# A change to a kernel

A Trainium2 kernel in raw Bass for eight cores. Each change is traced through the code before it is run; then its result is given, and at the end why.

## The inputs

From the reference program:

~~~python
kernel_name = 'mk_prb_d2_jaxref_r8_6cacd9'
~~~

The reference program's inputs, by name, type and shape, before any split over the cores:

~~~text
L0_attn_x: float32 [4, 1024, 128]
L0_attn_lambdas: float32 [6, 1, 1, 128]
L0_attn_k_A: float32 [128, 64]
L0_attn_k_B: float32 [64, 128]
L0_attn_g_A: float32 [128, 128]
L0_attn_g_B: float32 [128, 128]
L0_attn_w_A: float32 [128, 64]
L0_attn_w_B: float32 [64, 128]
L0_attn_w_miu: float32 [1, 1, 128]
L0_attn_a_A: float32 [128, 64]
L0_attn_a_B: float32 [64, 128]
L0_attn_a_time: float32 [1, 1, 128]
L0_attn_x_A: float32 [128, 192]
L0_attn_x_B: float32 [6, 32, 128]
L0_attn_x_miu: float32 [1, 1, 128]
L0_attn_x_time: float32 [2, 64]
L0_attn_gn_gamma: float32 [128]
L0_attn_gn_beta: float32 [128]
L0_attn_rW: float32 [128, 128]
L0_attn_kW: float32 [128, 128]
L0_attn_vW: float32 [128, 128]
L0_attn_oW: float32 [128, 128]
L0_ffn_Wr: float32 [128, 8]
L0_ffn_W1: float32 [8, 128, 192]
L0_ffn_W2: float32 [8, 192, 128]
L0_ffn_W3: float32 [8, 128, 192]
L1_attn_Wq: float32 [128, 128]
L1_attn_Wk: float32 [128, 128]
L1_attn_Wv: float32 [128, 128]
L1_attn_Wo: float32 [128, 128]
L1_ffn_shared_w1: float32 [512, 128]
L1_ffn_shared_w2: float32 [128, 512]
L1_ffn_experts_w1: float32 [8, 512, 128]
L1_ffn_experts_w2: float32 [8, 128, 512]
L1_ffn_gate_w: float32 [8, 128]
~~~

## The kernel

This version passes the check below. Parts that the changes do not touch are left out, as marked.

~~~python
from contextlib import ExitStack
import numpy as np
import concourse.bass as bass
from concourse import mybir
ALU = mybir.AluOpType
ACT = mybir.ActivationFunctionType
AX = mybir.AxisListType
F32 = mybir.dt.float32
F32R = mybir.dt.float32r
BF16 = mybir.dt.bfloat16
I32 = mybir.dt.int32
U32 = mybir.dt.uint32
NCORES = 8
P = 128
NC = 8
NB = NC // 2
TOK = NB * P
FIRST = NB - 1
NFULL = NC - FIRST
FTOK = NFULL * P
LN_EPS = 1e-5
NG = 6
MIXK = 32
LORA = 64
NH = 2
HS = P // NH
NU = NH * NC
GN_EPS = 1e-5 * NH
LEVELS = [1, 2, 4, 8, 16, 32, 64]
HALF = P // 2
MASKED_LEVELS = 5
NE = 8
HID0 = 192
K0 = NE * HID0 // P
PAIR_TILES = 2 * HID0 // P
H1 = 16
D1 = P // H1
WIN = 64
QUAD = 4
VW = D1 + 1
HPG = 32 // D1
NDUOS = NB * H1 // (2 * QUAD)
DUOS = H1 // (2 * QUAD)
MASKED = -1.0e30
NF = NE + 1
K1 = 4
PACKS = {
# ... lines 48 to 54 left out
MIX_A, MIX_B = "wkva", "rg"
WARM = [8, 4]
XD_ON_DVE = [(0, "w"), (0, "v")]
G_NO = {g: n for n, g in enumerate("rwkvag")}
ENDS = [(0, 3), (3, NFULL)]
PARTS = [(0, 3), (3, NFULL)]
PAST_GROUPS = {f"p{h}": [(c, h) for c in range(FIRST)] for h in range(NH)}
FULL_GROUPS = {**{f"c{FIRST}{h}": [(FIRST, h)] for h in range(NH)},
               **{f"c{c}{h}": [(c, h), (c + 1, h)] for h in range(NH) for c in range(NB, NC, 2)}}
GROUPS = {**PAST_GROUPS, **FULL_GROUPS}
TILE_GROUPS = [[g for g in GROUPS if GROUPS[g][0][0] < NB], [g for g in GROUPS if GROUPS[g][0][0] >= NB]]
HEAD_PAIRS = [[tuple(g for g in GROUPS if GROUPS[g][0][0] == c) for c in (0, FIRST)], [tuple(g for g in GROUPS if GROUPS[g][0][0] == c) for c in range(NB, NC, 2)]]
UNIT = {pair: u for u, pair in enumerate(pair for g in GROUPS.values() for pair in g)}
def turned(T):
    return [(u, 1 if u < len(PAST_GROUPS) * FIRST else 3) for u in range(8 * T, 8 * T + 8)]
def units(group):
    first = UNIT[GROUPS[group][0]]
    return slice(first, first + len(GROUPS[group]))
SPLIT_FROM = 3
AHEAD = 2
def split_no(kind, k):
    return 2 * (k - SPLIT_FROM) + (kind == "gate")
KEPT_PARTS = [(0, 0), (0, 1), (1, 0)]
PAUSE = {"rest": 24}
def cost(step):
    kind, arg = step[0], step[1:]
# ... lines 81 to 93 left out
def weave(*lists):
    spread = []
    for i, steps in enumerate(lists):
        steps = [s if isinstance(s, list) else [s] for s in steps]
        spans = [sum(PAUSE[s[0]] if s[0] in PAUSE else cost(s) for s in group) for group in steps]
        for n, group in enumerate(steps):
            spread.append(((sum(spans[:n]) + spans[n] / 2) / sum(spans), i, group))
    return [s for _, _, group in sorted(spread, key=lambda x: x[:2]) for s in group]
def schedule():
# ... lines 103 to 113 left out
        for ahead, part in ((AHEAD + 1, "w_hi"), (AHEAD, "w_lo")):
# ... lines 115 to 119 left out
    def filler(n):
        taken = []
        while n:
            taken.append(fill.pop(0))
            n -= taken[-1][0] not in ("w_hi", "w_lo")
        return taken
    def inverse(T):
        return [("inv", T, n, k) for n in LEVELS[1:] for k in "VD"]
    def levels(T):
        s = []
        for L in LEVELS:
            if L == LEVELS[0]:
                for pair in HEAD_PAIRS[T]:
                    s += [[("lev", 0, pair), ("keep", 0, pair)]] if pair[0] in FULL_GROUPS else []
            one, two = HEAD_PAIRS[T]
            s += [[("lev", L, one), ("keep", L, one), ("lev", L, two), ("grow", L, T), ("keep", L, two)], ("rest", L, T)]
        return s
# ... lines 137 to 160 left out
    s += [("X", NB), *filler(1), ("U", NB), *filler(1), ("S", NB), ("Y", NB),
          ("X", NB + 1), *filler(1), ("U", NB + 1), *filler(1), ("S", NB + 1), *filler(len(fill)), ("Y", NB + 1), ("gn", 0),
          ("X", NB + 2), ("gn_root", 0), later[0], ("U", NB + 2), ("gn_scale", 0), ("S", NB + 2), ("Y", NB + 2),
          ("X", NB + 3), ("f1", 0, 0), ("f1", 0, 1), ("zT", 0), ("U", NB + 3), ("o", 0), ("ln1", 0), ("ln1_root", 0),
          ("Y", NB + 3), ("ln1_norm", 0), ("gn", 1), later[1], ("x1T", 0), ("gn_root", 1), ("gn_scale", 1), ("qk", 0)]
    assert not fill
    att = [("sc", 0)]
    for n in range(NDUOS):
        att += [("pt", n), ("sc", n + 1), ("av", n)] if n < NDUOS - 1 else [("pt", n), ("av", n)]
    own_att = [att[:3 * NDUOS // 2], att[3 * NDUOS // 2:]]
    ends = {0: [("v", 0)], 1: [("zT", 1)], 2: [("logit1", 0), ("o", 1)], 3: [("ln1", 1)], 4: [("route1", 0)], 5: [("ln1_norm", 1)],
            7: [("x1T", 1)], 8: [("qk", 1)], 10: [("v", 1)], 12: [("logit1", 1)], 13: [("route1", 1)]}
    last = [("ctx", 1), ("cT", 1), ("o1", 1)]
    pairs = NF * K1 // 2
    sums = []
    for p in range(2):
        for j in range(pairs + (1 - p)):
            if j < pairs:
                s.append(("h1", p, j))
# ... lines 180 to 189 left out
                sums.append(("sum1", p, j // 2 - 1))
            if p == 0 and j % 2 == 0:
                s += ends.get(j, [])
            if (p, j) == (0, 5):
                s.append(("ln1_root", 1))
            if own_att[0] or p and own_att[1]:
                s.append(own_att[0 if own_att[0] else 1].pop(0))
            elif p and last and (last[0][0] != "o1" or j % 2 == 0):
                s.append(last.pop(0))
            if (p, j) == (0, pairs):
                s.append(("ctx", 0))
            if (p, j) == (1, 0):
                s += [("y1", 0, NF - 1), ("cT", 0)]
                sums.append(("sum1", 0, NF - 1))
            if not p or j < pairs - 4:
                s, sums = s + sums, []
            if (p, j) == (1, 1):
# ... lines 207 to 211 left out
    return s
def own_chunks(p):
    lo, hi = PARTS[p]
    return max(lo - 1, 0), hi - 1
def turn1(kind, p, n):
    return p * (NF if kind == "y1" else NF * K1 // 2) + n
def banks_of(step):
    kind, arg = step[0], step[1:]
# ... lines 220 to 251 left out
        return [f"{g}_{arg[0]}" for g in ("q1", "k1")]
    if kind == "v":
        return [f"{g}_{arg[0]}" for g in ("v1", "v1p")]
    if kind in ("sc", "pt"):
        return [f"{kind}{arg[0]}_{i}" for i in range(2)]
    if kind == "av":
        return [f"av{p}" for p in range(2) if arg[0] == DUOS * own_chunks(p)[0]]
    if kind in ("h1", "y1"):
        return [f"{kind}_{turn1(*step)}"]
    return []
QK_BANKS = {"q1_0": 0, "k1_0": 1}
SECOND_BANKS = {"v1_0": 2, "v1p_0": 3, "zT_1": 4, "logit1_0": 2, "o_1": 2, "x1T_1": 3, "q1_1": 3, "k1_1": 2, "v1_1": 2, "v1p_1": 3, "logit1_1": 2,
                "cT_0": 3, "o1_0": 2, "cT_1": 0, "o1_1": 1}
def psum_plan(steps):
    plan, turn, second = [], 0, False
    for step in steps:
        second = second or step[0] == "h1"
        for name in banks_of(step):
            if name.startswith("sc"):
                bank = int(name[-1])
            elif name.startswith("pt"):
                bank = 2 + int(name[-1])
            elif name.startswith("av"):
                bank = 4
            elif name.startswith("h1_"):
                bank = 5 + int(name[3:]) % 2
            elif name.startswith("y1_"):
                bank = 7
            elif second:
                bank = SECOND_BANKS[name]
            elif name in QK_BANKS:
                bank = QK_BANKS[name]
            else:
                bank = turn % 8
                turn += 1
            plan.append((name, bank))
    return plan
def build(nc, io, out):
    steps = schedule()
    plan = psum_plan(steps)
    bank_of, turn_of, turns, fill_of, fills_of = {}, {}, [0] * 8, {}, [0] * 8
    for name, b in plan:
        bank_of[name], turn_of[name], fill_of[name] = b, turns[b], fills_of[b]
        turns[b] += 1
        fills_of[b] += not name.startswith("av")
    with ExitStack() as ctx:
        def sb(name, shape, dt=F32):
            return ctx.enter_context(nc.sbuf_tensor(name, shape, dt))
        def sem(name):
            return ctx.enter_context(nc.semaphore(name))
        banks = [ctx.enter_context(nc.psum_tensor(f"bank{b}", [P, 512], F32)) for b in range(8)]
        bank_filled = [sem(f"bank_filled{b}") for b in range(8)]
        bank_taken = [sem(f"bank_taken{b}") for b in range(8)]
        def bank(name):
            return banks[bank_of[name]]
        def wait_free(eng, name):
            if turn_of[name]:
                eng.wait_ge(bank_taken[bank_of[name]], turn_of[name])
        def is_filled(name):
            return bank_filled[bank_of[name]], fill_of[name] + 1
        def is_taken(name):
            return bank_taken[bank_of[name]], turn_of[name] + 1
        def fills(name):
            return bank_filled[bank_of[name]], 1
        def takes(name):
            return bank_taken[bank_of[name]], 1
        def region(name, cols):
            whole, used = sb(name, [P, cols]), [0]
            def cut(*shape, rows=P):
                n = int(np.prod(shape))
                v = whole[0:rows, used[0]:used[0] + n]
                used[0] += n
                assert used[0] <= cols, (name, used[0], cols)
                if len(shape) == 2:
                    v = v.rearrange("p (a b) -> p a b", a=shape[0])
                if len(shape) == 3:
                    v = v.rearrange("p (a b c) -> p a b c", a=shape[0], b=shape[1])
                return v
# ... lines 330 to 372 left out
        norm = sb("norm", [P, NC])
        norm_inv = sb("norm_inv", [P, NC])
        bonus = sb("bonus", [P, NH * NFULL])
        hid_whole = sb("hid", [P, 2 * K1 * TOK])
        hid = hid_whole[:].rearrange("p (i k t) -> p i k t", i=2, k=K1)
        hid1 = hid_whole[:].rearrange("p (i k t) -> p i k t", i=4, k=K1)
        act0 = sb("act0", [P, 2, TOK])
        logits = sb("logits", [P, NFULL, NE])
        top = sb("top", [P, NFULL, 8])
        top_at = sb("top_at", [P, NFULL, 8], U32)
        top_atf = sb("top_atf", [P, NFULL, 8])
        top_gap = sb("top_gap", [P, NFULL])
        top_exp = sb("top_exp", [P, NFULL])
# ... lines 386 to 402 left out
        def chain_view(*shape):
            nonlocal at
            n = int(np.prod(shape))
            v = mix_tensor[:, at:at + n].rearrange("p (a b) -> p a b", a=shape[0])
            at += n
            assert at <= sum(sizes)
            return v
        k_tok, b_tok = chain_view(NC, P), chain_view(NC, P)
        inv = chain_view(NU // 2, HALF)
        X, U = chain_view(NU, HS), chain_view(NU, HS)
# ... lines 413 to 418 left out
        def F1_of(n0, n1):
            n, whole = K1 * P, mix_tensor if n0 < F1_first else xd_tensor
            first = 0 if n0 < F1_first else F1_first
            return whole[:, (n0 - first) * n:(n1 - first) * n]
# ... lines 423 to 430 left out
        A = cut(NU, 4, P)
        A_tensor, at1 = A.tensor, 0
        def layer1_view(*shape):
            nonlocal at1
            n = int(np.prod(shape))
            v = A_tensor[:, at1:at1 + n]
            at1 += n
            assert at1 <= NU * 4 * P
            if len(shape) == 2:
                v = v.rearrange("p (a b) -> p a b", a=shape[0])
            if len(shape) == 3:
                v = v.rearrange("p (a b c) -> p a b c", a=shape[0], b=shape[1])
            return v
# ... lines 444 to 449 left out
        ctx1 = layer1_view(NB, P)
        cT = layer1_view(TOK)
        acc1 = layer1_view(NB, P)
        prob_inv = layer1_view(NB, H1)
# ... lines 454 to 462 left out
        def made(name, k):
            assert k >= 1
            if name not in counts:
                counts[name] = sem(name)
            return counts[name], k
        def makes(name):
            if name not in counts:
                counts[name] = sem(name)
            counted[name] = counted.get(name, 0) + 1
            return counts[name], 1
        def settle(eng):
            eng.sem_inc(settled, 1)
        def cols(b, n=P):
            return slice(b * n, (b + 1) * n)
        def rows(h):
            return slice(h * HS, (h + 1) * HS)
        def tile_cols(T):
            return slice(T * TOK, (T + 1) * TOK)
        def full_cols(T):
            return slice(0, P) if T == 0 else slice(P, FTOK)
        def full_as_window(T):
            return slice(FIRST * P, NB * P) if T == 0 else slice(TOK, 2 * TOK)
        def halves_decay(L, T):
            d = (decay[:] if L == 1 else block_decay[L][:])[:, T * TOK // L:(T + 1) * TOK // L]
            return d.rearrange("p (g h) -> p g h", h=2)
        def halves(t, L):
            return t.rearrange("p (g h t) -> p g h t", h=2, t=L)
        def first(t, L):
            return t.rearrange("p s (g h t) -> p s g h t", h=2, t=L)[:, :, :, 0, :]
        def second(t, L):
            return t.rearrange("p s (g h t) -> p s g h t", h=2, t=L)[:, :, :, 1, :]
        act_half, act_used_by, before = {}, {}, [None, None]
# ... lines 495 to 500 left out
        def key_cols(p):
            b0, b1 = own_chunks(p)
            return (WIN + b0 * P if p else 0), WIN + b1 * P
        def gn_apply(eng, p):
            lo, hi = ENDS[p]
            us, n = slice(2 * lo, 2 * hi), 2 * (hi - lo)
            eng.tensor_tensor(y[:, us], y[:, us], gn_mom[:, us, 0:1].broadcast_to([P, n, HS]), ALU.subtract).then_inc(*makes("y_step"))
        def gn_scale(eng, p):
            lo, hi = ENDS[p]
            us, n = slice(2 * lo, 2 * hi), 2 * (hi - lo)
            eng.wait_ge(*made("gn_scale", p + 1))
            eng.wait_ge(*made("y_step", 3 * p + 1))
            eng.tensor_tensor(y[:, us], y[:, us], gn_rstd[:, us].unsqueeze(2).broadcast_to([P, n, HS]), ALU.mult).then_inc(*makes("y_step"))
            eng.wait_ge(*made("y_step", 3 * p + 2))
            ym = y[:, us].rearrange("p (b h) d -> p b (h d)", h=NH)
            eng.wait_ge(*made("z_add_step", 4))
            eng.tensor_tensor(ym, ym, g_tok[:, lo:hi, :], ALU.mult).then_inc(*makes("y_step"))
            eng.wait_ge(*made("y_step", 3 * p + 3))
            eng.tensor_tensor(ym, ym, z_add[:, lo:hi, :], ALU.add).then_inc(*makes("z_ready"))
        def own_half(h):
            return rows(h), cols(h, HALF)
        W_SLOTS = W_parts.shape[1]
# ... lines 523 to 525 left out
        def _(sp):
# ... lines 527 to 541 left out
            for p, last in ((0, "o1_0"), (1, f"y1_{turn1('y1', 1, NF - 1)}")):
                b = slice(*own_chunks(p))
                sp.wait_ge(*is_taken(last))
                sp.dma_start(out_chunks[:, b, :], acc1[:, b, :]).then_inc(out_done, 16)
            sp.wait_ge(out_done, 32)
        @block.gpsimd
        def _(pool):
            n = 0
            def link(ins):
                nonlocal n
                n += 1
                ins.then_inc(const_step, 1)
                pool.wait_ge(const_step, n)
# ... lines 555 to 569 left out
            for m, L in enumerate(LEVELS):
                G = P // (2 * L)
# ... lines 572 to 576 left out
            def second_half_masks():
                for h in range(2):
                    r, at = own_half(h)
                    link(pool.tensor_copy(own_mask[r], level_mask[r, 0:len(LEVELS) - 1, cols(h, HALF // 2)]))
                    link(pool.tensor_copy(own_ident[r], ident[r, at]))
                for m, L in enumerate(LEVELS[:MASKED_LEVELS]):
                    G, v = P // (2 * L), late_mask[:, m, :].rearrange("p (g t) -> p g t", t=L)
                    link(pool.memset(v, 1.0))
                    link(pool.affine_select(out=v, in_=v, compare_op=ALU.is_ge, fill=0.0, base=-L,
                                            pattern=[[-2 * L, G], [0, L]], channel_multiplier=1))
                    link(pool.affine_select(out=v, in_=v, compare_op=ALU.is_ge, fill=0.0, base=2 * L - 1,
                                            pattern=[[2 * L, G], [0, L]], channel_multiplier=-1))
# ... lines 589 to 610 left out
            def step(kind, *arg):
# ... lines 612 to 624 left out
                if kind == "normb":
                    T = arg[0]
# ... lines 627 to 648 left out
                if kind == "grow":
                    L, T = arg
# ... lines 651 to 656 left out
                    G, F = TOK // (2 * L), P // (2 * L)
# ... lines 658 to 667 left out
                if kind == "bonus":
# ... lines 669 to 673 left out
                    pool.tensor_tensor(z_add.rearrange("p b (h n) -> p (b h) n", h=NH), v_tok[:, FIRST:NC, :].rearrange("p b (h n) -> p (b h) n", h=NH),
                                       bonus[:].unsqueeze(2).broadcast_to([P, NH * NFULL, HS]), ALU.mult).then_inc(*makes("z_add_step"))
                    pool.wait_ge(*made("z_add_step", 1))
                    pool.tensor_tensor(z_add, z_add, W["beta"].unsqueeze(1).broadcast_to([P, NFULL, P]), ALU.add).then_inc(*makes("z_add_step"))
                    pool.wait_ge(*made("z_add_step", 2))
                    pool.tensor_tensor(z_add, z_add, g_tok[:], ALU.mult).then_inc(*makes("z_add_step"))
                    pool.wait_ge(*made("z_add_step", 3))
                    pool.tensor_tensor(g_tok[:], g_tok[:], W["gamma"].unsqueeze(1).broadcast_to([P, NFULL, P]), ALU.mult).then_inc(*makes("z_add_step"))
                    attention_constants()
                if kind == "gn_scale" and arg[0] == len(ENDS) - 1:
# ... lines 684 to 688 left out
                if kind == "f1":
                    e, n = turn1("y1", *arg), arg[1]
                    pool.wait_ge(F1_in[max(i for i, s in enumerate(F1_stretches) if s[0] <= n)], 16)
                    if e >= 2:
                        pool.wait_ge(*is_filled(f"h1_{(e - 2) * K1 // 2 + 1}"))
                    pool.wait_ge(*is_filled(split_names[-1]))
                    hi, lo = F1_parts[:, e % 2, 0, :], F1_parts[:, e % 2, 1, :]
# ... lines 696 to 698 left out
                if kind == "qk" and arg[0] == 0:
                    pool.wait_ge(*is_filled("q1_0"))
                    for v in (v1, v1p):
                        pool.memset(v.rearrange("p b h d -> p (b h) d")[:, :, D1:VW], 1.0).then_inc(*makes("ones_ready"))
                if kind == "inv0":
                    T = arg[0]
# ... lines 705 to 718 left out
        def _(act):
            act.wait_ge(front_consts, 1)
            def bring(function):
                act.activation(table_bait[:], ident[:, 0:1], function)
            bring(ACT.Sqrt)
            def copy(dst, src, name):
                act.wait_ge(*is_filled(name))
                act.activation(dst, src, ACT.Copy).then_inc(*takes(name))
# ... lines 727 to 739 left out
            def step(kind, *arg):
                if kind == "x_parts":
                    act.wait_ge(*is_taken("xnT1"))
                    act.activation(x0_parts[:, 0, :], xnT[:, 1 + TOK:1 + 2 * TOK], ACT.Copy).then_inc(*makes("x0_rounded"))
                if kind == "w_hi":
                    which, k = arg
# ... lines 746 to 750 left out
                if kind == "stats":
                    T = arg[0]
                    act.wait_ge(*made("norm_var0", T + 1))
                    act.activation(rstd[:, NB * T:NB * T + NB], rstd[:, NB * T:NB * T + NB], ACT.Sqrt).then_inc(*makes("norm_root0"))
                if kind == "xnT":
                    T = arg[0]
                    copy(xnT[:, 1 + T * TOK:1 + (T + 1) * TOK], bank(f"xnT{T}")[:], f"xnT{T}")
                if kind == "mix":
                    T = arg[0]
                    n = full_cols(T)
                    act.wait_ge(*is_filled(f"mixA{T}"))
                    act.activation(mixA[:, tile_cols(T)], bank(f"mixA{T}")[:], ACT.Tanh).then_inc(*takes(f"mixA{T}"))
                    act.wait_ge(*is_filled(f"mixB{T}"))
                    act.activation(mixB[:, n], bank(f"mixB{T}")[0:2 * MIXK, 0:n.stop - n.start], ACT.Tanh).then_inc(*takes(f"mixB{T}"))
                if kind in ("route0", "route1"):
                    L, p, (b0, b1) = kind[-1], *((arg[0], own_chunks(arg[0])) if arg else (0, (0, NFULL)))
                    act.wait_ge(*made("gap_ready" + L, p + 1))
                    act.activation(top_exp[:, b0:b1], top_gap[:, b0:b1], ACT.Exp).then_inc(*makes("top_exp" + L))
                if kind == "low":
# ... lines 770 to 772 left out
                    act.wait_ge(*is_filled(f"low{T}{g}"))
                    act.activation(low[g][:, at], bank(f"low{T}{g}")[0:m, 0:n], ACT.Copy if g == "a" else ACT.Tanh).then_inc(*takes(f"low{T}{g}"))
                if kind == "proj":
                    T, g = arg
# ... lines 777 to 793 left out
                if kind == "norm":
                    T = arg[0]
# ... lines 796 to 799 left out
                if kind == "normb":
                    T = arg[0]
                    act.wait_ge(*is_taken(f"normb{T}"))
                    act.activation(ra[:, 1, tile_cols(T)], kn[:, tile_cols(T)], ACT.Copy, scale=-1.0).then_inc(*makes("ra_ready"))
                if kind == "keep" and arg[0] == 0:
                    for g in arg[1]:
# ... lines 806 to 824 left out
                if kind == "turn":
                    T = arg[0]
# ... lines 827 to 833 left out
                if kind == "tok":
                    T = arg[0]
# ... lines 836 to 846 left out
                if kind in ("hid", "hid3"):
# ... lines 848 to 850 left out
                    if act_used_by[name]:
                        act.wait_ge(*is_taken(act_used_by[name]))
                    act.activation(act0[:, act_half[name], :], bank(name)[:], ACT.Silu).then_inc(*takes(name))
                if kind == "gn" and arg[0] == 0:
                    bring(ACT.Sqrt)
# ... lines 856 to 894 left out
                if kind == "sc":
# ... lines 896 to 898 left out
                    for i in range(2):
                        act.wait_ge(*made("neg_max_ready", 2 * n + i + 1))
                        if n >= 2:
                            act.wait_ge(*is_filled(f"pt{n - 2}_{i}"))
                        for u in range(QUAD):
                            ins = act.activation(prob[:, n % 2, i, cols(u)], bank(f"sc{n}_{i}")[:, cols(u)], ACT.Exp, bias=neg_max[:, n % 2, i, u:u + 1])
                        ins.then_inc(*takes(f"sc{n}_{i}"))
                if kind == "h1":
                    i = turn1(kind, *arg)
                    act.wait_ge(*is_filled(f"h1_{i}"))
                    if i >= 2:
                        act.wait_ge(*is_taken(f"h1_{i - 2}"))
                    act.activation(act0[:, i % 2, :], bank(f"h1_{i}")[:], ACT.Tanh, scale=0.5).then_inc(*makes("tanh_done"))
                if kind == "cT":
                    b0, b1 = own_chunks(arg[0])
                    copy(cT[:, b0 * P:b1 * P], bank(f"cT_{arg[0]}")[:, 0:(b1 - b0) * P], f"cT_{arg[0]}")
            for s in steps:
                step(*s)
        @block.vector
        def _(dve):
            dve.wait_ge(front_consts, 1)
            def norm_stats(layer, src, lo, hi):
                for b in range(lo, hi):
                    dve.bn_stats(stats[:, b, :], src(b)).then_inc(*makes(f"norm_stats{layer}"))
                for b in range(lo, hi):
                    dve.wait_ge(*made(f"norm_stats{layer}", b + 1))
                    settle(dve)
                    dve.bn_aggr(moments[:, b, :], stats[:, b, :]).then_inc(*makes(f"norm_moments{layer}"))
                dve.wait_ge(*made(f"norm_moments{layer}", hi))
                dve.tensor_scalar(rstd[:, lo:hi], moments[:, lo:hi, 1], LN_EPS, None, ALU.add).then_inc(*makes(f"norm_var{layer}"))
            def norm_apply(layer, src, dst, lo, hi, turn, ready):
                dve.wait_ge(*made(f"norm_root{layer}", turn))
                dve.reciprocal(rstd[:, lo:hi], rstd[:, lo:hi]).then_inc(*makes(f"norm_rstd{layer}"))
                dve.wait_ge(*made(f"norm_rstd{layer}", turn))
                for b in range(lo, hi):
                    dve.tensor_scalar(dst(b), src(b), moments[:, b, 0:1], rstd[:, b:b + 1], ALU.subtract, ALU.mult).then_inc(*makes(ready))
# ... lines 935 to 1002 left out
            def step(kind, *arg):
                if kind == "x_parts":
                    dve.wait_ge(*made("x0_rounded", 1))
                    dve.tensor_tensor(x0_parts[:, 1, :], xnT[:, 1 + TOK:1 + 2 * TOK], x0_parts[:, 0, :], ALU.subtract).then_inc(*makes("x0_split"))
                if kind == "stats":
                    T = arg[0]
                    dve.wait_ge(x_in[T], 16)
                    norm_stats(0, lambda b: x_tile[:, b, :], NB * T, NB * T + NB)
                if kind == "xnT":
                    T = arg[0]
# ... lines 1013 to 1015 left out
                if kind == "mixin":
                    T = arg[0]
# ... lines 1018 to 1020 left out
                    dve.wait_ge(*is_taken(f"xnT{T}"))
                    dve.tensor_tensor(dx[:, at], xnT[:, T * TOK:(T + 1) * TOK], xnT[:, now], ALU.subtract).then_inc(*makes("dx_ready"))
                    dve.wait_ge(*made("dx_ready", T + 1))
                    dve.scalar_tensor_tensor(out=xm[:, at], in0=dx[:, at], scalar=W["x_miu"], in1=xnT[:, now],
# ... lines 1025 to 1033 left out
                if kind == "miu":
# ... lines 1035 to 1039 left out
                    if (T, g) in XD_ON_DVE:
                        dve.wait_ge(*is_taken(f"miu{T}{g}"))
                        dve.tensor_tensor(dst, dst, xnT[:, 1 + T * TOK:1 + (T + 1) * TOK], ALU.add).then_inc(*makes(f"xd_{g}{T}"))
                if kind == "miu3":
                    g = arg[0]
# ... lines 1045 to 1047 left out
                if kind == "proj" and arg[1] == "w":
                    T = arg[0]
                    dve.wait_ge(*is_taken(f"w{T}"))
                    dve.tensor_scalar(decay[:, tile_cols(T)], decay[:, tile_cols(T)], 2.0 ** -115, float(np.exp(-0.5)), ALU.max, ALU.mult).then_inc(*makes("decay_ready"))
                if kind == "norm":
                    T = arg[0]
# ... lines 1054 to 1059 left out
                    dve.tensor_tensor(kn[:, tile_cols(T)].rearrange("p (b t) -> p b t", b=NB), ident[:].unsqueeze(1).broadcast_to([P, NB, P]),
                                      norm_inv[:, b].unsqueeze(2).broadcast_to([P, NB, P]), ALU.mult).then_inc(*makes("norm_diag_ready"))
                if kind == "normb":
                    T = arg[0]
# ... lines 1064 to 1077 left out
                if kind == "grow":
                    L, T = arg
# ... lines 1080 to 1086 left out
                    v = bk[:, :, tile_cols(T)].rearrange("p s (g h t) -> p s g h t", h=2, t=L)[:, :, :, 0, :]
                    dve.tensor_tensor(v, v, dv[:, :, 1:2].unsqueeze(1).broadcast_to([P, 2, G, L]), ALU.mult).then_inc(*makes(f"grown{T}"))
                if kind == "inv0":
                    T = arg[0]
# ... lines 1091 to 1097 left out
                    for h, v in enumerate(odd):
                        r, at = own_half(h)
                        a = A[r, us, 3, at].rearrange("p u (g h) -> p u g h", h=2)[:, :, :, 1]
                        dve.tensor_tensor(v, a, own_mask[r, 0, :].unsqueeze(1).broadcast_to([HALF, 8, HALF // 2]), ALU.mult).then_inc(*makes("inv_base"))
                    i = own_ident[:].rearrange("p (g h) -> p g h", h=2)[:, :, 1].unsqueeze(1).broadcast_to([P, 8, HALF // 2])
                    dve.wait_ge(*made("inv_base", 2 * T + 2))
# ... lines 1104 to 1231 left out
                if kind == "sc":
                    n = arg[0]
                    for i in range(2):
                        dve.wait_ge(*is_filled(f"sc{n}_{i}"))
                        if n >= 2:
                            dve.wait_ge(*is_taken(f"sc{n - 2}_{i}"))
                        dve.tensor_reduce(neg_max[:, n % 2, i, :], bank(f"sc{n}_{i}")[:].rearrange("p (u s) -> p u s", u=QUAD),
                                          AX.X, ALU.max, negate=True).then_inc(*makes("neg_max_ready"))
                if kind == "pt":
# ... lines 1241 to 1243 left out
                    if n >= 2:
                        dve.wait_ge(*made("av_done", n - 1))
                    for i in range(2):
                        dve.wait_ge(*is_filled(f"pt{n}_{i}"))
                        dve.tensor_copy(pT[:, n % 2, i, :], bank(f"pt{n}_{i}")[:]).then_inc(*takes(f"pt{n}_{i}"))
                if kind == "hid1":
                    p, j = arg
                    i, e = turn1(kind, *arg), turn1("y1", p, j // 2)
                    dve.wait_ge(*made("tanh_done", i + 1))
                    dve.wait_ge(*is_filled(f"y1_{e - 4}" if e >= 4 else f"y0_{NE - 1}_1"))
                    dve.scalar_tensor_tensor(out=hid1[:, e % 4, 2 * (j % 2):2 * (j % 2) + 2, :].rearrange("p k t -> p (k t)"),
                                             in0=act0[:, i % 2, :], scalar=1.0,
                                             in1=bank(f"h1_{i}")[:], op0=ALU.add, op1=ALU.mult).then_inc(*takes(f"h1_{i}"))
                if kind == "sum1":
                    p, n = arg
                    e = turn1("y1", *arg)
                    b0, b1 = own_chunks(p)
                    dve.wait_ge(*is_filled(f"y1_{e}"))
# ... lines 1262 to 1268 left out
                    dve.wait_ge(*made("comb_ready1", p + 1))
                    for b in range(b0, b1):
                        ins = dve.scalar_tensor_tensor(out=acc1[:, b, :], in0=bank(f"y1_{e}")[:, cols(b - b0)],
                                                       scalar=comb[1][:, b, n - 1:n], in1=acc1[:, b, :], op0=ALU.mult, op1=ALU.add)
                    ins.then_inc(*takes(f"y1_{e}"))
                if kind == "ctx":
                    p = arg[0]
                    b0, b1 = own_chunks(p)
                    av = bank(f"av{p}")[:, 0:(b1 - b0) * H1 * VW].rearrange("p (h d) -> p h d", d=VW)
                    inv_sum = prob_inv[:, b0:b1, :].rearrange("p b h -> p (b h)").unsqueeze(2)
                    dve.wait_ge(*made("av_done", DUOS * b1))
                    dve.reciprocal(inv_sum, av[:, :, D1:VW]).then_inc(*makes("prob_inv_ready"))
                    dve.wait_ge(*made("prob_inv_ready", p + 1))
                    dve.tensor_tensor(ctx1[:, b0:b1, :].rearrange("p b (h d) -> p (b h) d", d=D1), av[:, :, 0:D1],
                                      inv_sum.broadcast_to([P, (b1 - b0) * H1, D1]), ALU.mult).then_inc(*takes(f"av{p}"))
                if kind == "o1":
                    p = arg[0]
                    b0, b1 = own_chunks(p)
                    dve.wait_ge(*is_filled(f"o1_{p}"))
                    dve.wait_ge(*is_taken(f"y1_{turn1('y1', p, o1_after[p])}"))
                    dve.tensor_tensor(acc1[:, b0:b1, :], acc1[:, b0:b1, :], bank(f"o1_{p}")[:, 0:(b1 - b0) * P].rearrange("p (b d) -> p b d", b=b1 - b0),
# ... lines 1290 to 1293 left out
        def _(pe):
            pe.wait_ge(front_consts, 1)
            def mm(dst, lhsT, rhs, start=True, stop=True, onto=False):
                return pe.matmul(dst, lhsT, rhs, start=start, stop=stop, skip_group_check=onto)
            def keep_warm(n):
                for _ in range(n):
                    mm(banks[7][:, 0:P], ident[:], ident[:])
            def warm_wait(n):
                wait_free(pe, f"y1_{turn1('y1', 0, 0)}")
                keep_warm(n)
            keep_warm(WARM[0])
            def step(kind, *arg):
                if kind == "xnT":
                    T = arg[0]
# ... lines 1308 to 1312 left out
                if kind == "mix":
                    T = arg[0]
# ... lines 1315 to 1373 left out
                if kind == "norm":
                    T = arg[0]
# ... lines 1376 to 1381 left out
                if kind == "normb":
                    T = arg[0]
# ... lines 1384 to 1386 left out
                if kind == "lev":
                    L, pair = arg
                    T = 0 if pair[0] in TILE_GROUPS[0] else 1
# ... lines 1390 to 1413 left out
                if kind == "turn":
                    T = arg[0]
# ... lines 1416 to 1456 left out
                if kind == "tok":
                    T = arg[0]
# ... lines 1459 to 1511 left out
                if kind in ("hid", "gate"):
# ... lines 1513 to 1516 left out
                    if k < SPLIT_FROM:
                        mm(bank(name)[:], w[:, cols(k)], xnT[:, 1 + TOK:1 + 2 * TOK]).then_inc(*fills(name))
                        return
                    i = split_no(kind, k)
# ... lines 1521 to 1539 left out
                    def product(odd, i, k, lo, hi, **flags):
                        tile0 = PAIR_TILES * pairs[i]
                        lhsT = hid3[lo:hi, tile0 + k, :] if of_past else hid[lo:hi, arg[0] % 2, k, cols(2 * half + i)]
                        return mm(bank(names[odd])[:, cols(i)], lhsT, W2[lo:hi, tile0 + k, :], onto=True, **flags)
# ... lines 1544 to 1586 left out
                if kind == "qk":
# ... lines 1588 to 1594 left out
                    wait_free(pe, f"q1_{p}")
                    mm(bank(f"q1_{p}")[:, 0:(b1 - b0) * P], W["Wq"], x1nT[:, WIN + b0 * P:WIN + b1 * P]).then_inc(*fills(f"q1_{p}"))
                    wait_free(pe, f"k1_{p}")
                    mm(bank(f"k1_{p}")[:, 0:k1 - k0], W["Wk"], x1nT[:, k0:k1]).then_inc(*fills(f"k1_{p}"))
# ... lines 1599 to 1606 left out
                if kind == "sc":
                    n = arg[0]
                    b, part = n // DUOS, 0 if n // DUOS < own_chunks(0)[1] else 1
                    pe.wait_ge(*is_taken(f"k1_{part}"))
                    pe.wait_ge(*is_taken(f"q1_{part}"))
                    pe.wait_ge(*made("attention_consts", 1))
                    mask = key_mask_first if b == 0 else key_mask
                    for i in range(2):
                        wait_free(pe, f"sc{n}_{i}")
                        mm(bank(f"sc{n}_{i}")[:], fold[:], mask[:].rearrange("p w s -> p (w s)").unsqueeze(1).broadcast_to([P, 2, 2 * P]))
                    for u in range(QUAD):
                        p, w = u // 2, u % 2
                        for i in range(2):
# ... lines 1620 to 1622 left out
                            if u == QUAD - 1:
                                ins.then_inc(*fills(f"sc{n}_{i}"))
                if kind == "pt":
                    n = arg[0]
                    if n == 0:
                        warm_wait(5)
                    for i in range(2):
                        pe.wait_ge(*is_taken(f"sc{n}_{i}"))
                        wait_free(pe, f"pt{n}_{i}")
                        for u in range(QUAD):
                            ins = pe.transpose(bank(f"pt{n}_{i}")[:, cols(u)], prob[:, n % 2, i, cols(u)], ident[:])
                        ins.then_inc(*fills(f"pt{n}_{i}"))
                if kind == "av":
                    n = arg[0]
                    b, part = n // DUOS, 0 if n // DUOS < own_chunks(0)[1] else 1
                    b0 = own_chunks(part)[0]
                    if n == DUOS * b0:
                        wait_free(pe, f"av{part}")
                        pe.wait_ge(*made("ones_ready", 2))
                    pe.wait_ge(*is_taken(f"v1p_{part}"))
                    for i in range(2):
                        pe.wait_ge(*is_taken(f"pt{n}_{i}"))
                        for p in range(2):
                            for j in range(2):
                                head = QUAD * (2 * (n % DUOS) + i) + 2 * p + j
                                for w, values in ((0, v1p), (1, v1)):
                                    turned_p = pT[:, n % 2, i, cols(2 * p + w)]
                                    ins = mm(bank(f"av{part}")[cols(w, WIN), cols(H1 * (b - b0) + head, VW)], turned_p[:, cols(j, WIN)], values[:, b, head, :])
                    ins.then_inc(*makes("av_done"))
                if kind == "h1":
                    p, j = arg
                    b0, b1 = own_chunks(p)
                    n, name = (b1 - b0) * P, f"h1_{turn1(kind, *arg)}"
                    e = turn1("y1", p, j // 2)
# ... lines 1657 to 1666 left out
                if kind == "y1":
# ... lines 1668 to 1670 left out
                    pe.wait_ge(F2_in, 16)
                    pe.wait_ge(*is_taken(f"h1_{turn1('h1', p, 2 * n + 1)}"))
                    wait_free(pe, f"y1_{e}")
                    for b in range(b1 - b0):
                        for k in range(K1):
                            ins = mm(bank(f"y1_{e}")[:, cols(b)], hid1[:, e % 4, k, cols(b)], F2[:, K1 * n + k, :],
                                     start=k == 0, stop=k == K1 - 1)
                    ins.then_inc(*fills(f"y1_{e}"))
                if kind == "cT":
                    p = arg[0]
                    b0, b1 = own_chunks(p)
                    pe.wait_ge(*is_taken(f"av{p}"))
                    wait_free(pe, f"cT_{p}")
                    for b in range(b0, b1):
                        ins = pe.transpose(bank(f"cT_{p}")[:, cols(b - b0)], ctx1[:, b, :], ident[:])
                    ins.then_inc(*fills(f"cT_{p}"))
                if kind == "o1":
                    p = arg[0]
# ... lines 1689 to 1696 left out
def kernel(**inputs):
# ... lines 1698 to 1706 left out
    def own_rows(g):
        group = MIX_A if g in MIX_A else MIX_B
        i, m = group.index(g), mixes.index(G_NO[g])
        wide = np.zeros((len(group) * MIXK, P), np.float32)
        wide[i * MIXK:(i + 1) * MIXK] = x_B[m * MIXK:(m + 1) * MIXK]
        return wide
# ... lines 1713 to 1720 left out
    def packed(name, **more):
        got = {**named, **more}
        return np.concatenate([np.concatenate([got[k], np.zeros((P - r, n), np.float32)]) if r < P else got[k]
                               for k, r, n in PACKS[name]], axis=1)
# ... lines 1725 to 1733 left out
    for core in range(NCORES):
# ... lines 1735 to 1740 left out
    io = {n.removeprefix("in_"): nc.dram_tensor(n, v.shape, mybir.dt.from_np(v.dtype), kind="ExternalInput").ap()
          for n, v in maps[0].items()}
    out = nc.dram_tensor("out", (TOK, P), F32, kind="ExternalOutput").ap()
# ... lines 1744 to 1747 left out
~~~

## The check

Each version is built for the chip and then run in the instruction-level simulator with its race detector on. The run must end, and the outputs must be finite and agree with the reference within bounds. A version can fail by a data race, a semaphore race, a deadlock, NaN or inf, wrong values, a read of memory that it has not written, or a refusal by the build. The simulator fills memory that was never written with NaN and refuses most reads of bytes that still belong to an earlier tile.

## Change 1, to the kernel above

~~~diff
--- before.py
+++ after.py
@@ -164,13 +164,13 @@
           ("X", NB + 3), ("f1", 0, 0), ("f1", 0, 1), ("zT", 0), ("U", NB + 3), ("o", 0), ("ln1", 0), ("ln1_root", 0),
           ("Y", NB + 3), ("ln1_norm", 0), ("gn", 1), later[1], ("x1T", 0), ("gn_root", 1), ("gn_scale", 1), ("qk", 0)]
     assert not fill
-    att = [("sc", 0)]
+    att = [[("sc", 0)]]
     for n in range(NDUOS):
-        att += [("pt", n), ("sc", n + 1), ("av", n)] if n < NDUOS - 1 else [("pt", n), ("av", n)]
+        att += [[("pt", n)], [("sc", n + 1)], [("av", n), ("ctx", n)]] if n < NDUOS - 1 else [[("pt", n)], [("av", n), ("ctx", n)]]
     own_att = [att[:3 * NDUOS // 2], att[3 * NDUOS // 2:]]
     ends = {0: [("v", 0)], 1: [("zT", 1)], 2: [("logit1", 0), ("o", 1)], 3: [("ln1", 1)], 4: [("route1", 0)], 5: [("ln1_norm", 1)],
             7: [("x1T", 1)], 8: [("qk", 1)], 10: [("v", 1)], 12: [("logit1", 1)], 13: [("route1", 1)]}
-    last = [("ctx", 1), ("cT", 1), ("o1", 1)]
+    last = [("cT", 1), ("o1", 1)]
     pairs = NF * K1 // 2
     sums = []
     for p in range(2):
@@ -193,11 +193,9 @@
             if (p, j) == (0, 5):
                 s.append(("ln1_root", 1))
             if own_att[0] or p and own_att[1]:
-                s.append(own_att[0 if own_att[0] else 1].pop(0))
+                s += own_att[0 if own_att[0] else 1].pop(0)
             elif p and last and (last[0][0] != "o1" or j % 2 == 0):
                 s.append(last.pop(0))
-            if (p, j) == (0, pairs):
-                s.append(("ctx", 0))
             if (p, j) == (1, 0):
                 s += [("y1", 0, NF - 1), ("cT", 0)]
                 sums.append(("sum1", 0, NF - 1))
@@ -255,12 +253,12 @@
     if kind in ("sc", "pt"):
         return [f"{kind}{arg[0]}_{i}" for i in range(2)]
     if kind == "av":
-        return [f"av{p}" for p in range(2) if arg[0] == DUOS * own_chunks(p)[0]]
+        return [f"av{arg[0]}"]
     if kind in ("h1", "y1"):
         return [f"{kind}_{turn1(*step)}"]
     return []
 QK_BANKS = {"q1_0": 0, "k1_0": 1}
-SECOND_BANKS = {"v1_0": 2, "v1p_0": 3, "zT_1": 4, "logit1_0": 2, "o_1": 2, "x1T_1": 3, "q1_1": 3, "k1_1": 2, "v1_1": 2, "v1p_1": 3, "logit1_1": 2,
+SECOND_BANKS = {"v1_0": 2, "v1p_0": 3, "zT_1": 3, "logit1_0": 2, "o_1": 2, "x1T_1": 3, "q1_1": 3, "k1_1": 2, "v1_1": 2, "v1p_1": 3, "logit1_1": 2,
                 "cT_0": 3, "o1_0": 2, "cT_1": 0, "o1_1": 1}
 def psum_plan(steps):
     plan, turn, second = [], 0, False
@@ -272,9 +270,9 @@
             elif name.startswith("pt"):
                 bank = 2 + int(name[-1])
             elif name.startswith("av"):
-                bank = 4
+                bank = 2
             elif name.startswith("h1_"):
-                bank = 5 + int(name[3:]) % 2
+                bank = 4 + int(name[3:]) % 3
             elif name.startswith("y1_"):
                 bank = 7
             elif second:
@@ -376,7 +374,7 @@
         hid_whole = sb("hid", [P, 2 * K1 * TOK])
         hid = hid_whole[:].rearrange("p (i k t) -> p i k t", i=2, k=K1)
         hid1 = hid_whole[:].rearrange("p (i k t) -> p i k t", i=4, k=K1)
-        act0 = sb("act0", [P, 2, TOK])
+        act0 = sb("act0", [P, 3, TOK])
         logits = sb("logits", [P, NFULL, NE])
         top = sb("top", [P, NFULL, 8])
         top_at = sb("top_at", [P, NFULL, 8], U32)
@@ -906,9 +904,9 @@
                 if kind == "h1":
                     i = turn1(kind, *arg)
                     act.wait_ge(*is_filled(f"h1_{i}"))
-                    if i >= 2:
-                        act.wait_ge(*is_taken(f"h1_{i - 2}"))
-                    act.activation(act0[:, i % 2, :], bank(f"h1_{i}")[:], ACT.Tanh, scale=0.5).then_inc(*makes("tanh_done"))
+                    if i >= 3:
+                        act.wait_ge(*is_taken(f"h1_{i - 3}"))
+                    act.activation(act0[:, i % 3, :], bank(f"h1_{i}")[:], ACT.Tanh, scale=0.5).then_inc(*makes("tanh_done"))
                 if kind == "cT":
                     b0, b1 = own_chunks(arg[0])
                     copy(cT[:, b0 * P:b1 * P], bank(f"cT_{arg[0]}")[:, 0:(b1 - b0) * P], f"cT_{arg[0]}")
@@ -1252,7 +1250,7 @@
                     dve.wait_ge(*made("tanh_done", i + 1))
                     dve.wait_ge(*is_filled(f"y1_{e - 4}" if e >= 4 else f"y0_{NE - 1}_1"))
                     dve.scalar_tensor_tensor(out=hid1[:, e % 4, 2 * (j % 2):2 * (j % 2) + 2, :].rearrange("p k t -> p (k t)"),
-                                             in0=act0[:, i % 2, :], scalar=1.0,
+                                             in0=act0[:, i % 3, :], scalar=1.0,
                                              in1=bank(f"h1_{i}")[:], op0=ALU.add, op1=ALU.mult).then_inc(*takes(f"h1_{i}"))
                 if kind == "sum1":
                     p, n = arg
@@ -1272,15 +1270,15 @@
                                                        scalar=comb[1][:, b, n - 1:n], in1=acc1[:, b, :], op0=ALU.mult, op1=ALU.add)
                     ins.then_inc(*takes(f"y1_{e}"))
                 if kind == "ctx":
-                    p = arg[0]
-                    b0, b1 = own_chunks(p)
-                    av = bank(f"av{p}")[:, 0:(b1 - b0) * H1 * VW].rearrange("p (h d) -> p h d", d=VW)
-                    inv_sum = prob_inv[:, b0:b1, :].rearrange("p b h -> p (b h)").unsqueeze(2)
-                    dve.wait_ge(*made("av_done", DUOS * b1))
+                    n, heads = arg[0], 2 * QUAD
+                    b, d = n // DUOS, n % DUOS
+                    av = bank(f"av{n}")[:, 0:heads * VW].rearrange("p (h d) -> p h d", d=VW)
+                    inv_sum = prob_inv[:, b, cols(d, heads)].unsqueeze(2)
+                    dve.wait_ge(*made("av_done", n + 1))
                     dve.reciprocal(inv_sum, av[:, :, D1:VW]).then_inc(*makes("prob_inv_ready"))
-                    dve.wait_ge(*made("prob_inv_ready", p + 1))
-                    dve.tensor_tensor(ctx1[:, b0:b1, :].rearrange("p b (h d) -> p (b h) d", d=D1), av[:, :, 0:D1],
-                                      inv_sum.broadcast_to([P, (b1 - b0) * H1, D1]), ALU.mult).then_inc(*takes(f"av{p}"))
+                    dve.wait_ge(*made("prob_inv_ready", n + 1))
+                    dve.tensor_tensor(ctx1[:, b, cols(d, heads * D1)].rearrange("p (h d) -> p h d", d=D1), av[:, :, 0:D1],
+                                      inv_sum.broadcast_to([P, heads, D1]), ALU.mult).then_inc(*takes(f"av{n}"))
                 if kind == "o1":
                     p = arg[0]
                     b0, b1 = own_chunks(p)
@@ -1635,19 +1633,19 @@
                 if kind == "av":
                     n = arg[0]
                     b, part = n // DUOS, 0 if n // DUOS < own_chunks(0)[1] else 1
-                    b0 = own_chunks(part)[0]
-                    if n == DUOS * b0:
-                        wait_free(pe, f"av{part}")
+                    wait_free(pe, f"av{n}")
+                    if n == 0:
                         pe.wait_ge(*made("ones_ready", 2))
                     pe.wait_ge(*is_taken(f"v1p_{part}"))
                     for i in range(2):
                         pe.wait_ge(*is_taken(f"pt{n}_{i}"))
                         for p in range(2):
                             for j in range(2):
-                                head = QUAD * (2 * (n % DUOS) + i) + 2 * p + j
+                                own_head = QUAD * i + 2 * p + j
+                                head = 2 * QUAD * (n % DUOS) + own_head
                                 for w, values in ((0, v1p), (1, v1)):
                                     turned_p = pT[:, n % 2, i, cols(2 * p + w)]
-                                    ins = mm(bank(f"av{part}")[cols(w, WIN), cols(H1 * (b - b0) + head, VW)], turned_p[:, cols(j, WIN)], values[:, b, head, :])
+                                    ins = mm(bank(f"av{n}")[cols(w, WIN), cols(own_head, VW)], turned_p[:, cols(j, WIN)], values[:, b, head, :])
                     ins.then_inc(*makes("av_done"))
                 if kind == "h1":
                     p, j = arg
@@ -1679,7 +1677,7 @@
                 if kind == "cT":
                     p = arg[0]
                     b0, b1 = own_chunks(p)
-                    pe.wait_ge(*is_taken(f"av{p}"))
+                    pe.wait_ge(*is_taken(f"av{DUOS * b1 - 1}"))
                     wait_free(pe, f"cT_{p}")
                     for b in range(b0, b1):
                         ins = pe.transpose(bank(f"cT_{p}")[:, cols(b - b0)], ctx1[:, b, :], ident[:])
~~~

### Trace

1. The hunks in order.
 - `schedule`: `att` becomes a list of groups. `("ctx", n)` follows each `("av", n)`, `last` loses `("ctx", 1)`, the pop becomes `s +=`, and the `(0, pairs)` ctx goes.
 - `banks_of`: each `av` step names its own `av{n}`.
 - `SECOND_BANKS`: `zT_1` moves from bank 4 to 3. `psum_plan`: `av*` moves from bank 4 to 2, and `h1_*` from banks 5-6 to 4-6.
 - `act0`: 2 slots become 3. The ACT `h1` and DVE `hid1` steps index `i % 3`, and the reuse wait looks back 3.
 - DVE `ctx`: one duo at a time, 8 heads, with `prob_inv`, `ctx1`, `av_done` and `prob_inv_ready`.
 - PE `av`: `wait_free` for each n, columns by `own_head`. PE `cT`: waits on `av{DUOS * b1 - 1}`.

2. Constants. NB=4, H1=16, QUAD=4, so NDUOS=8 and DUOS=2. `own_chunks(0)`=(0,2), `own_chunks(1)`=(2,4). D1=8, VW=9, pairs=18.

3. Group list. `att` has 1+7*3+2 = 24 groups and `own_att` cuts at 12. First half: sc0 | pt0 sc1 av0 | pt1 sc2 av1 | pt2 sc3 av2 | pt3 sc4, popped at (0,0) to (0,11). Second half: av3 | pt4 sc5 av4 | ... | pt7, av7, popped at (1,0) to (1,11). The old flat list had 24 entries too, so every position stays. `last` gives cT 1 at (1,12). At (1,13) o1 fails `j % 2 == 0`, so it goes at (1,14), its old place.

4. Does cT 0 still follow its ctx? At (1,0) the pop adds av3, ctx3, then `s += [("y1", 0, NF - 1), ("cT", 0)]`. PE waits `is_taken("av3")`, and ctx3 is earlier on DVE. For cT 1 the name is av7, and ctx7 comes at (1,11). Both close.

5. Counters on bank 2. The plan gives `av{n}` a turn but no fill (`fills_of[b] += not name.startswith("av")`). PE increments `av_done` for av, never `bank_filled`, and DVE increments `takes(f"av{n}")`. So each turn has one take and each non-av turn one fill. `turn_of` for av0 counts pt0_0, logit1_0 and o_1. Can takes from ACT and DVE swap? Each printed fill waits for all earlier turns through `wait_free`, so two takes on one bank are never pending together.

6. First trips on bank 2. (0,0): v1_0. (0,1): pt0_0. (0,2): logit1_0, o_1. (0,3): av0, ctx0. (0,4): pt1_0. PE av0 waits for every earlier take; DVE copies pt0_0 at (0,1) and `is_taken("pt0_0")` is also waited. If o_1 is released in its own step, that is at (0,2), and the even-key `ends` entries come before the attention pop (the odd-key lines are left out). ctx0 waits `av_done` >= 1, reads bank 2, takes it, and pt1_0 waits for that take. PE write and DVE read cannot meet in the bank.

7. Middle trip. (0,8): qk 1 with k1_1 in bank 2, sc3; (0,9): av2, ctx2; (0,10): v1_1 in bank 2, then pt3_0; (0,12): logit1_1; (1,0): av3, ctx3. The `av_done` wait is 3 for ctx2 and 4 for ctx3. All waits point to earlier steps, since each engine walks the same list. Last trip: av7 waits for pt7, ctx7 for 8, and cT_1 is in bank 0, whose sc7_0 was taken by the ACT exp.

8. Can ctx n on DVE lock PE out? PE before av3 at (1,0) has h1_18, which needs h1_15 taken in bank 4 (15%3=0, 18%3=0), a hid1 earlier on DVE. av n needs both `pt{n}` takes, which DVE issued before ctx n. The later `pt` copy waits `av_done` n-1, already past. No cycle in the printed order. The exact hid1 lag sits in left-out lines of `schedule`; three banks instead of two loosen it.

9. Contents of av. For i, p, j the `own_head` = 4i+2p+j runs 0..7, and `head` = 8*(n%2)+`own_head` equals the old head. Output columns 9*own_head reach 72, within 512. Partitions are w*64 to w*64+64. Each matmul has start and stop, and none accumulates, so the `has_written` clearing of a bank described on the Trainium skill's PSUM page changes no data here. The 16 regions per partition half pair are disjoint where they must be and all of columns 0..71 on 128 partitions is written before ctx reads `0:heads * VW` = 72.

10. Contents of ctx. `b = n // 2`, `d = n % 2`. `prob_inv[:, b, cols(d, 8)]` covers 0:8 or 8:16. `ctx1[:, b, cols(d, 64)]` covers 0:64 or 64:128, rearranged as 8 by 8. Over n=0..7 this fills all four chunks. The reciprocal's result is waited on with `prob_inv_ready` n+1, one increment per ctx, 8 in all. The tensor_tensor has one PSUM input and one SBUF input, which the skill's PSUM page allows for VectorE.

11. `ctx1` and `prob_inv` are views over the tensor of `A`, now first written at (0,3) instead of at (0,18). Could layer 0 still read A? PE reads of A belong to steps up to `("Y", NB + 3)`, before av0 on PE, and the skill's TensorE page says matmuls complete in program order. ctx0 waits av0's increment. Views made by `layer1_view` advance `at1` and do not overlap each other.

12. `h1` ring. h1_0 bank 4, h1_1 bank 5, h1_2 bank 6, h1_3 bank 4, ..., h1_35 bank 6 (35%3=2). Tanh 3 writes slot 0 after `is_taken("h1_0")`; hid1 0 takes the bank when it has read both slot 0 and the bank. Tanh 2 writes slot 2, which layer 0 does not use if `act_half` stays 0/1 (assignment left out; the old shape had two). Slots 0 and 1 meet layer 0 in the same trips as before; that first overwrite rests on h1_0's fill, which follows x1T 0, itself behind layer 0's result. PE waits at h1 are partly left out.

13. Does the `F1_parts` reuse still hold? Pool waits `is_filled(h1_{2(e-2)+1})`, looked up by name in the recomputed plan. For e=2 that is h1_1 in bank 5, and PE's completion order covers h1_0 too. Closed.

14. Bank 4 is now held by h1 from (0,0), and `zT_1` leaves it. In bank 3: v1p_0 (0,0), pt0_1 then zT_1 at (0,1), pt1_1 (0,4), pt2_1 then x1T_1 (0,7), q1_1 (0,8), v1p_1 (0,10), pt3_1, cT_0. Is zT_1 released inside step zT? The taker is left out; the layer-0 sequence puts zT well before `o`, which fits a copy in step zT, but the printed lines do not prove it.

15. Space: `act0` grows 512 fp32 = 2048 bytes per partition; the total cannot be formed. Width: one h1 pair is 2*256 = 512 columns, so a slot fits. No printed line keeps an old `av{p}` name.

16. Weighing. No certain fault was found. Riskiest new access: DVE ctx n reading bank 2 between pt turns. `dve.wait_ge(*made("av_done", n + 1))` closes it on one side and `wait_free` of the next bank 2 turn on the other. Left over are the unseen taker of zT_1 and the 2 KiB of SBUF. The forecast is that it passes.

Verdict before the run: it passes the check (chance of passing: 83 in 100).

### Result

The version passed the check. It also gave the right result on a Trainium2 chip.

## Why change 1 passed

A near version failed with a data race:

~~~text
PsumBankConflict: PSUM bank conflict (core 0): DVE READ(bank7) and the earlier PE WRITE(bank7) both use PSUM bank 7, partitions 0-31, and nothing orders them: the earlier instruction is PE instruction #1055 and engine DVE is only synchronized with PE instructions through #1044.
Prior Instruction I-4084 :  PE Matmult out=[dt.float32@bank7_set+301:[[512, 64], [1, 9]]] in=[dt.float32@A_layer1_set+3885:[[8192, 128], [1, 9]], dt.float32@ra_set+576:[[2048, 128], [1, 64]]] start_tensor_calc=True stop_tensor_calc=True tile_size=(128, 64) tile_position=(0, 0) 
[cut]
~~~

From that version to this one (the hunks that bear on the fault; 3 others are left out):

~~~diff
--- before.py
+++ after.py
@@ -255,9 +254,8 @@
         return [f"{kind}{arg[0]}_{i}" for i in range(2)]
     if kind == "av":
-        return [f"av{arg[0] // DUOS}"] if arg[0] % DUOS == 0 else []
+        return [f"av{arg[0]}"]
     if kind in ("h1", "y1"):
         return [f"{kind}_{turn1(*step)}"]
     return []
-AV_BANK = 8
 QK_BANKS = {"q1_0": 0, "k1_0": 1}
 SECOND_BANKS = {"v1_0": 2, "v1p_0": 3, "zT_1": 3, "logit1_0": 2, "o_1": 2, "x1T_1": 3, "q1_1": 3, "k1_1": 2, "v1_1": 2, "v1p_1": 3, "logit1_1": 2,
@@ -273,5 +271,5 @@
                 bank = 2 + int(name[-1])
             elif name.startswith("av"):
-                bank = AV_BANK
+                bank = 2
             elif name.startswith("h1_"):
                 bank = 4 + int(name[3:]) % 3
@@ -290,5 +288,5 @@
     steps = schedule()
     plan = psum_plan(steps)
-    bank_of, turn_of, turns, fill_of, fills_of = {}, {}, [0] * 9, {}, [0] * 9
+    bank_of, turn_of, turns, fill_of, fills_of = {}, {}, [0] * 8, {}, [0] * 8
     for name, b in plan:
         bank_of[name], turn_of[name], fill_of[name] = b, turns[b], fills_of[b]
@@ -301,7 +299,6 @@
             return ctx.enter_context(nc.semaphore(name))
         banks = [ctx.enter_context(nc.psum_tensor(f"bank{b}", [P, 512], F32)) for b in range(8)]
-        banks.append(banks[7][:, 2 * P:4 * P])
         bank_filled = [sem(f"bank_filled{b}") for b in range(8)]
-        bank_taken = [sem(f"bank_taken{b}") for b in range(9)]
+        bank_taken = [sem(f"bank_taken{b}") for b in range(8)]
         def bank(name):
             return banks[bank_of[name]]
@@ -1274,12 +1271,13 @@
                     ins.then_inc(*takes(f"y1_{e}"))
                 if kind == "ctx":
-                    b = arg[0]
-                    av = bank(f"av{b}")[:, 0:H1 * VW].rearrange("p (h d) -> p h d", d=VW)
-                    inv_sum = prob_inv[:, b, :].unsqueeze(2)
-                    dve.wait_ge(*made("av_done", DUOS * (b + 1)))
+                    n, heads = arg[0], 2 * QUAD
+                    b, d = n // DUOS, n % DUOS
+                    av = bank(f"av{n}")[:, 0:heads * VW].rearrange("p (h d) -> p h d", d=VW)
+                    inv_sum = prob_inv[:, b, cols(d, heads)].unsqueeze(2)
+                    dve.wait_ge(*made("av_done", n + 1))
                     dve.reciprocal(inv_sum, av[:, :, D1:VW]).then_inc(*makes("prob_inv_ready"))
-                    dve.wait_ge(*made("prob_inv_ready", b + 1))
-                    dve.tensor_tensor(ctx1[:, b, :].rearrange("p (h d) -> p h d", d=D1), av[:, :, 0:D1],
-                                      inv_sum.broadcast_to([P, H1, D1]), ALU.mult).then_inc(*takes(f"av{b}"))
+                    dve.wait_ge(*made("prob_inv_ready", n + 1))
+                    dve.tensor_tensor(ctx1[:, b, cols(d, heads * D1)].rearrange("p (h d) -> p h d", d=D1), av[:, :, 0:D1],
+                                      inv_sum.broadcast_to([P, heads, D1]), ALU.mult).then_inc(*takes(f"av{n}"))
                 if kind == "o1":
                     p = arg[0]
@@ -1636,6 +1634,6 @@
                     n = arg[0]
                     b, part = n // DUOS, 0 if n // DUOS < own_chunks(0)[1] else 1
-                    if n % DUOS == 0:
-                        wait_free(pe, f"av{b}")
+                    wait_free(pe, f"av{n}")
+                    if n == 0:
                         pe.wait_ge(*made("ones_ready", 2))
                     pe.wait_ge(*is_taken(f"v1p_{part}"))
~~~

The place most likely to break was the bank that `av` writes and `ctx` reads. Each duo is now a full turn of bank 2. `banks_of` names `av{n}` for each n, `wait_free(pe, f"av{n}")` holds PE until every earlier turn of the bank is taken, and `takes(f"av{n}")` comes on the instruction that ends DVE's read. The next filler, a `pt`, `v1_1` or similar, needs that take. PE's write and DVE's read of the bank therefore never overlap.

The near version gave `av` a ninth entry, `banks.append(banks[7][:, 2 * P:4 * P])`, with its own `bank_taken`. That is the upper half of physical bank 7, where `y1_*` lives under another counter. The two users had disjoint columns but shared the bank. Its `ctx` waited for `DUOS * (b + 1)` of `av_done`, which covers its own `av` matmuls, but `wait_free` on the ninth entry never saw the other user. The message shows a DVE read of bank 7 beside PE instruction #1055, a matmul with `[1, 9]` output, so an `av` matmul. DVE was synchronized only through #1044. The reader is likely `sum1` on `y1`, though the message does not name it. The deciding rule, in the message and the Trainium skill's PSUM page: two engines must be ordered per bank and quadrant, not per address.

The trace in hindsight. The forecast was right. Steps 5, 6 and 16 decided it: one turn and one take for each `av{n}`, with bank 2 held from the first matmul until `ctx` ends. The trips in steps 6 and 7 agree with the group list: pt0 at (0,1), pt1 at (0,4), av2 and ctx2 at (0,9). Step 5's words "two takes on one bank are never pending together" hold for the printed fills. Steps 8, 12 and 14 rested on left-out lines: the hid1 lag, `act_half` and the taker of `zT_1`. The run settles all three, and the SBUF space of step 15.

To carry over. When a PSUM result moves into a bank with other users, check that it takes turns on that physical bank's own counters; disjoint columns under a separate counter do not keep PE writes and DVE reads apart.
